# A change to a kernel

A Trainium2 kernel in raw Bass. Each change is traced through the code before it is run; then its result is given, and at the end why.

## The inputs

The reference program's inputs, by name, type and shape:

~~~text
x: float32 [12500, 128]
src: int32 [200000]
dst: int32 [200000]
edge_type_4: int32 [200000]
node_type_3: int32 [12500]
L0_gnn_W_in: float32 [3, 128, 128]
L0_gnn_b_in: float32 [3, 128]
L0_gnn_Wk: float32 [2, 3, 128, 128]
L0_gnn_bk: float32 [2, 3, 128]
L0_gnn_Wq: float32 [2, 3, 128, 128]
L0_gnn_bq: float32 [2, 3, 128]
L0_gnn_Wv: float32 [2, 3, 128, 128]
L0_gnn_bv: float32 [2, 3, 128]
L0_gnn_Wa: float32 [2, 3, 128, 128]
L0_gnn_ba: float32 [2, 3, 128]
L0_gnn_a_rel: float32 [2, 4, 4, 32, 32]
L0_gnn_m_rel: float32 [2, 4, 4, 32, 32]
L0_gnn_mu: float32 [2, 4, 4]
L0_gnn_skip: float32 [2, 3]
~~~

## The kernel

This version passes the check below. Parts that the changes do not touch are left out, as marked.

~~~python
from contextlib import ExitStack
import concourse.bass as bass
from concourse import mybir
F32 = mybir.dt.float32
BF16 = mybir.dt.bfloat16
I32 = mybir.dt.int32
ALU = mybir.AluOpType
ACT = mybir.ActivationFunctionType
AX = mybir.AxisListType
N, E, D = 12500, 200000, 128
H, DH, LAYERS, TYPES, RELS = 4, 32, 2, 3, 4
P = 128
TILES = -(-N // P)
NP = TILES * P
SPB, SPG = 32, 4
# ... lines 16 to 18 left out
SK = STEPS // P
EPAD = SK * P * P
EP, EF = 125, E // 125
HW = DH + 1
AW = H * HW
SLOTS = 3
BANK = 512
BIG = 1e38
EPS = 1e-5
FAR = 20000.0
WHY = "computed on the chip from the step number and clamped by construction"
class Phase:
    def __init__(self, nc, tag):
        self.nc, self.tag, self.stack = nc, tag, ExitStack()
        self.semaphores = []
        self.stack.callback(self.clear_semaphores)
    def clear_semaphores(self):
        if self.semaphores:
            self.nc.clear_and_free_semaphores(self.semaphores)
            self.nc.all_engine_barrier()
    def sb(self, name, shape, dtype=F32):
        return self.stack.enter_context(self.nc.sbuf_tensor(f"{self.tag}_{name}", shape, dtype))
    def ps(self, name, shape, dtype=F32):
        return self.stack.enter_context(self.nc.psum_tensor(f"{self.tag}_{name}", shape, dtype))
    def sem(self, name):
        self.semaphores.append(self.nc.alloc_semaphore(f"{self.tag}_{name}"))
        return self.semaphores[-1]
def dram_ap(ap, offset, pattern):
    return bass.AP(tensor=ap.tensor, offset=offset, ap=pattern)
def edge_plan(nc, dram, const):
    ph = Phase(nc, "plan")
    with ph.stack:
        sb, sem = ph.sb, ph.sem
# ... lines 52 to 56 left out
        type_i, type_f = sb("type_i", [100, N // 100], I32), sb("type_f", [100, N // 100])
# ... lines 58 to 66 left out
        tile_of, tile_base, is_first = sb("tile_of", [P, SK]), sb("tile_base", [P, SK]), sb("is_first", [P, SK])
# ... lines 68 to 72 left out
        before, link = sb("before", [P, SK, P]), sb("link", [P, SK, P])
        whole, link_next = sb("whole", [P, SK]), sb("link_next", [P, SK])
# ... lines 75 to 79 left out
        s_load, s_type, s_flat, s_last = sem("s_load"), sem("s_type"), sem("s_flat"), sem("s_last")
        s_set, s_io, s_v, s_cnt, s_gather = sem("s_set"), sem("s_io"), sem("s_v"), sem("s_cnt"), sem("s_gather")
        s_key, s_before, s_link, s_next, s_t, s_tc, s_out = (
            sem(n) for n in ("s_key", "s_before", "s_link", "s_next", "s_t", "s_tc", "s_out"))
        mark = {}
        def by_step(ap):
            return ap.rearrange("(k p) -> p k", p=P)
        with nc.Block() as block:
            @block.vector
            def _(dve):
                count = [0]
                def then(instruction):
                    count[0] += 1
                    instruction.then_inc(s_v, 1)
                    dve.wait_ge(s_v, count[0])
# ... lines 95 to 162 left out
            def _(pool):
                pool.memset(const["ident"][:, :], 0.0).then_inc(s_set, 1)
                pool.memset(const["ones"][:, :], 1.0).then_inc(s_set, 1)
                pool.memset(const["zero16"][:, :], 0.0).then_inc(s_set, 1)
                pool.memset(zeros[:, :], 0.0).then_inc(s_set, 1)
                pool.memset(big_row[:, :], -BIG).then_inc(s_set, 1)
                pool.memset(tail_row[:, :], 0.0).then_inc(s_set, 1)
                pool.memset(tail_dst[:, :], FAR).then_inc(s_set, 1)
                pool.iota(tile_i[:, :], [[1, TILES]], base=0, channel_multiplier=0).then_inc(s_io, 1)
                pool.iota(tile_slot_i[:, :], [[0, -(-TILES // SLOTS)], [1, SLOTS]], base=0, channel_multiplier=0).then_inc(s_io, 1)
                pool.iota(step_i[:, :], [[P, SK]], base=0, channel_multiplier=1).then_inc(s_io, 1)
                pool.iota(column_i[:, :], [[1, P]], base=0, channel_multiplier=0).then_inc(s_io, 1)
                pool.iota(const["row_i"][:, :], [[1, 1]], base=0, channel_multiplier=1).then_inc(s_io, 1)
                pool.memset(const["sums"][:, TILES + 1, :], 0.0)
                pool.wait_ge(s_set, 7)
                pool.affine_select(out=const["ident"][:, :], in_=const["ident"][:, :], compare_op=ALU.not_equal,
                                   fill=1.0, base=0, pattern=[[-1, P]], channel_multiplier=1).then_inc(s_set, 1)
                pool.wait_ge(s_flat, 64)
                pool.wait_ge(s_v, mark["chunk"])
                for k in range(SK):
                    for to, table in ((rows, dram["edge_row"]), (dsts, dram["edge_dst"])):
                        pool.indirect_dma_start(
                            to[:, k, :], None, table,
                            bass.IndirectOffsetOnAxis(ap=chunk_i[:, k:k + 1], axis=0)).then_inc(s_gather, 16)
            @block.sync
            def _(sp):
# ... lines 189 to 222 left out
            def _(pe):
                pe.wait_ge(s_set, 8)
                pe.wait_ge(s_v, mark["count"])
                pe.matmul(count_ps[:, :], const["ones"][:, :], chunks_before[:, :], start=True, stop=True).then_inc(s_cnt, 1)
                pe.wait_ge(s_gather, 16 * 2 * SK)
                pe.wait_ge(s_v, mark["key"])
                for k in range(SK):
                    for m, what in ((0, rows), (1, local)):
                        if k:
                            pe.wait_ge(s_tc, 2 * (k - 1) + m + 1)
                        pe.transpose(turn_ps[:, m, 0:P], what[:, k, :], const["ident"][:, :]).then_inc(s_t, 1)
def at_least(engine, semaphore, value):
    if not isinstance(value, int) or value > 0:
        engine.wait_ge(semaphore, value)
def node_phase(nc, dram, const, layer):
    from_x, ends = layer == 0, layer == LAYERS
    ph = Phase(nc, f"node{layer}")
    with ph.stack:
        sb, ps, sem = ph.sb, ph.ps, ph.sem
        q, sums = const["q"], const["sums"]
        w1, b1 = sb("w1", [P, TYPES, P]), sb("b1", [TYPES, P])
        if not from_x:
            skip_all, skip_col, stay = sb("skip_all", [P, TYPES]), sb("skip_col", [TYPES, 1]), sb("stay", [TYPES, P])
            weight, recip = sb("weight", [P, H]), sb("recip", [P, 2, H])
            mean_v, g = sb("mean_v", [P, 2, P]), sb("g", [P, 2, P])
            h_old, stayed = sb("h_old", [P, 2, P]), sb("stayed", [P, P])
# ... lines 249 to 255 left out
        else:
            summed, stats, moment = sb("summed", [P, P]), sb("stats", [P, 6]), sb("moment", [P, 2])
            moments = sb("moments", [P, TILES, 2])
            spread, rstd = sb("spread", [P, TILES]), sb("rstd", [P, TILES])
        x = sb("x", [P, 2, P])
        types, types3, onehot = sb("types", [P, 2, P]), sb("types3", [TYPES, 2, P]), sb("onehot", [TYPES, 2, P])
# ... lines 262 to 264 left out
        s_w, s_wv, s_ws, s_z, s_chain, s_out, s_pause, s_aggr = (
            sem(n) for n in ("s_w", "s_wv", "s_ws", "s_z", "s_chain", "s_out", "s_pause", "s_aggr"))
        s_in, s_hst, s_tst = ([sem(f"{n}{u}") for u in range(2)] for n in ("s_in", "s_hst", "s_tst"))
        s_mean, s_g, s_x, s_it, s_h, s_stay, s_hs, s_ht = (
            sem(n) for n in ("s_mean", "s_g", "s_x", "s_it", "s_h", "s_stay", "s_hs", "s_ht"))
        s_qkv, s_kv, s_tab, s_tk, s_tv, s_y, s_norm = (
            sem(n) for n in ("s_qkv", "s_kv", "s_tab", "s_tk", "s_tv", "s_y", "s_norm"))
        mark = {}
        loads = 3 if from_x or not ends else 4
        table_out = None if ends else dram["table"][layer].rearrange("(r n) c -> n r c", r=RELS)
        def over_tiles(engine, turn):
            turn((0, 0, 0), None)
            for i in (1, 2, 3):
                turn((i, i % 2, i // 2), (i - 1, (i - 1) % 2, (i - 1) // 2))
            with engine.Fori(2, TILES // 2) as k:
                turn((k * 2, 0, k), (k * 2 - 1, 1, k - 1))
                turn((k * 2 + 1, 1, k), (k * 2, 0, k))
            turn(None, (TILES - 1, 1, TILES // 2 - 1))
        def is_tile(i, number):
            return isinstance(i, int) and i == number
        with nc.Block() as block:
            @block.vector
            def _(dve):
                count = [0]
                def then(instruction):
                    count[0] += 1
                    instruction.then_inc(s_wv, 1)
                    dve.wait_ge(s_wv, count[0])
# ... lines 293 to 307 left out
                    then(dve.tensor_scalar(stay[:, :], const["ones"][0:TYPES, :], skip_col[:, :], None, ALU.mult))
                    then(dve.tensor_scalar(stay[:, :], stay[:, :], -1.0, 1.0, ALU.mult, ALU.add))
                mark["weights"] = count[0]
                def mean(i, u):
                    at_least(dve, s_g, i - 1)
                    one = sums[:, bass.ds(i + 1, 1), :].rearrange("p o (h c) -> p (o h) c", c=HW)
# ... lines 314 to 349 left out
                def second_half(i, u, k):
                    if ends:
                        dve.wait_ge(s_y, i + 1)
                        at_least(dve, s_norm, i * 4)
                        dve.tensor_tensor(summed[:, :], k_ps[:, 0:P], x[:, u, :], ALU.add).then_inc(s_norm, 1)
                        dve.wait_ge(s_norm, i * 4 + 1)
                        dve.tensor_copy(q[:, bass.ds(i, 1), :].rearrange("p o c -> p (o c)"), summed[:, :]).then_inc(s_norm, 1)
                        dve.bn_stats(stats[:, :], summed[:, :]).then_inc(s_norm, 1)
                        dve.wait_ge(s_norm, i * 4 + 3)
                        dve.sem_inc(s_pause, 1)
                        dve.bn_aggr(moment[:, :], stats[:, :]).then_inc(s_aggr, 1)
                        dve.wait_ge(s_aggr, i + 1)
                        dve.tensor_copy(moments[:, bass.ds(i, 1), :].rearrange("p o c -> p (o c)"), moment[:, :]).then_inc(s_norm, 1)
# ... lines 363 to 366 left out
                def turn(new, old):
                    if new:
                        first_half(*new)
                    if old:
                        second_half(*old)
                over_tiles(dve, turn)
                if ends:
                    done = TILES * 4
                    dve.wait_ge(s_norm, done)
                    dve.tensor_scalar(spread[:, :], moments[:, :, 1], EPS, None, ALU.add).then_inc(s_norm, 1)
                    dve.wait_ge(s_z, 1)
                    dve.reciprocal(rstd[:, :], rstd[:, :]).then_inc(s_norm, 1)
                    dve.wait_ge(s_norm, done + 2)
                    with dve.Fori(0, TILES) as i:
                        one = q[:, bass.ds(i, 1), :].rearrange("p o c -> p (o c)")
                        dve.tensor_scalar(one, one, moments[:, bass.ds(i, 1), 0:1].rearrange("p o c -> p (o c)"),
                                          rstd[:, bass.ds(i, 1)], ALU.subtract, ALU.mult).then_inc(s_norm, 1)
            @block.scalar
            def _(act):
                if not from_x:
                    act.wait_ge(s_w, mark_loads(from_x, ends))
                    act.activation(skip_all[:, :], skip_all[:, :], ACT.Sigmoid)
                    act.activation(skip_col[:, :], skip_col[:, :], ACT.Sigmoid).then_inc(s_ws, 1)
                def gelu(i, u):
                    act.wait_ge(s_mean, i + 1)
                    at_least(act, s_x, i - 1)
                    act.activation(g[:, u, :], mean_v[:, u, :], ACT.Gelu_apprx_tanh).then_inc(s_g, 1)
                def turn(new, old):
                    if old and not ends:
                        i, u, k = old
                        act.wait_ge(s_qkv, i + 1)
                        act.activation(q[:, bass.ds(i, 1), :].rearrange("p o c -> p (o c)"), qkv_ps[:, 0:P], ACT.Copy)
                        at_least(act, s_tab, i)
                        act.activation(kv_t[:, :], qkv_ps[:, P:3 * P], ACT.Copy).then_inc(s_kv, 1)
                    if new and from_x:
                        i, u, k = new
                        act.wait_ge(s_h, i + 1)
                        at_least(act, s_ht, i - 1)
                        at_least(act, s_hst[u], k * 16)
                        act.activation(h[:, u, :], h_ps[:, 0:P], ACT.Copy).then_inc(s_hs, 1)
                    if new and not from_x:
                        i, u, k = new
                        if is_tile(i, 0):
                            gelu(0, 0)
                        gelu(i + 1, 1 - u)
                    if old and not ends:
                        i, u, k = old
                        act.wait_ge(s_tab, i + 1)
                        at_least(act, s_tst[u], k * 16)
                        act.activation(table[:, u, :, P:2 * P], v_ps[:, :].rearrange("p (r c) -> p r c", c=P),
                                       ACT.Copy).then_inc(s_tv, 1)
                over_tiles(act, turn)
                if ends:
                    act.wait_ge(s_norm, TILES * 4 + 1)
                    act.activation(rstd[:, :], spread[:, :], ACT.Sqrt).then_inc(s_z, 1)
            @block.sync
            def _(sp):
                w_name, b_name = ("W_in", "b_in") if from_x else ("Wa", "ba")
                pick = (lambda name: dram[name]) if from_x else (lambda name: dram[name][layer - 1])
                to_in = lambda ap: ap.rearrange("t i o -> i t o")
                sp.dma_start(w1[:, :, :], to_in(pick(w_name))).then_inc(s_w, 16)
                sp.dma_start(b1[:, :], pick(b_name)).then_inc(s_w, 16)
                if not from_x:
                    skip = dram["skip"][layer - 1]
                    sp.dma_start(skip_all[:, :], skip.unsqueeze(0).broadcast_to([P, TYPES])).then_inc(s_w, 16)
                    sp.dma_start(skip_col[:, :], skip.unsqueeze(1), allow_slow_non_contiguous=True).then_inc(s_w, 16)
                if not ends:
                    for to, bias, name in ((wq, bq, "q"), (wk, bk, "k"), (wv, bv, "v")):
                        sp.dma_start(to[:, :, :], to_in(dram["W" + name][layer])).then_inc(s_w, 16)
                        sp.dma_start(bias[:, :], dram["b" + name][layer]).then_inc(s_w, 16)
                    sp.dma_start(mu[:, :], dram["mu"][layer].rearrange("r h -> (r h)").unsqueeze(0).broadcast_to(
                        [P, RELS * H])).then_inc(s_w, 16)
                    sp.wait_ge(s_wv, mark["cleared"])
                    for to, name in ((ak, "a_rel"), (am, "m_rel")):
                        for hd in range(H):
                            part = slice(hd * DH, (hd + 1) * DH)
                            sp.dma_start(to[part, :, part], dram[name][layer][:, hd, :, :].rearrange(
                                "r d e -> d r e")).then_inc(s_w, 16)
                def loads_of(i, u, k):
# ... lines 446 to 448 left out
                    sp.dma_start(types[:, u, :], row.broadcast_to([P, P])).then_inc(s_in[u], 16)
                    sp.dma_start(types3[:, u, :], row.broadcast_to([TYPES, P])).then_inc(s_in[u], 16)
                    if from_x or ends:
                        if isinstance(i, int) and i == TILES - 1:
                            sp.dma_start(x[0:N - i * P, u, :], dram["x"][i * P:N, :]).then_inc(s_in[u], 16)
                        else:
                            sp.dma_start(x[:, u, :], dram["x"][at, :]).then_inc(s_in[u], 16)
                    if not from_x:
                        sp.dma_start(h_old[:, u, :], dram["h_t"][layer - 1][:, at]).then_inc(s_in[u], 16)
                def stores_of(i, u, k):
# ... lines 459 to 461 left out
                    sp.dma_start(dram["h_t"][layer][:, bass.ds(i * P, P)], h[:, u, :]).then_inc(s_hst[u], 16)
                    sp.wait_ge(s_tk, i + 1)
                    sp.wait_ge(s_tv, i + 1)
                    sp.dma_start(table_out[bass.ds(i * P, P), :, :], table[:, u, :, :]).then_inc(s_tst[u], 16)
# ... lines 466 to 475 left out
                for i in (TILES - 2, TILES - 1):
                    stores_of(i, i % 2, k)
                if ends:
                    full = TILES - 1
                    sp.wait_ge(s_norm, TILES * 4 + 2 + TILES)
                    sp.dma_start(dram["out"][0:full * P, :].rearrange("(m p) c -> p m c", p=P), q[:, 0:full, :]).then_inc(s_out, 16)
                    sp.dma_start(dram["out"][full * P:N, :], q[0:N - full * P, full, :]).then_inc(s_out, 16)
                    sp.wait_ge(s_out, 32)
                else:
                    for u in range(2):
                        sp.wait_ge(s_hst[u], 16 * (TILES // 2))
                        sp.wait_ge(s_tst[u], 16 * (TILES // 2))
            @block.tensor
            def _(pe):
                ident = const["ident"]
                pe.wait_ge(s_w, mark_loads(from_x, ends))
                pe.wait_ge(s_wv, mark["weights"])
                def turn_inputs(i, u, k):
                    if from_x:
                        pe.wait_ge(s_in[u], (k + 1) * (16 * loads))
                    else:
                        pe.wait_ge(s_g, i + 1)
                    at_least(pe, s_it, i)
                    pe.transpose(in_ps[:, 0:P], (x if from_x else g)[:, u, :], ident[:, :]).then_inc(s_x, 1)
                def linear(i, u):
                    pe.wait_ge(s_it, i + 1)
                    at_least(pe, s_hs, i)
                    if not from_x:
                        pe.matmul(h_ps[:, P:2 * P], stay[:, :], onehot[:, u, :], start=True, stop=True)
                    for t in range(TYPES):
                        pe.matmul(h_ps[:, 0:P], w1[:, t, :], in_typed[:, t, :], start=t == 0, stop=False)
                    pe.matmul(h_ps[:, 0:P], b1[:, :], onehot[:, u, :], start=False, stop=True).then_inc(s_h, 1)
                def project(i, u):
                    if ends:
                        pe.wait_ge(s_hs, i + 1)
                        at_least(pe, s_norm, i * 4)
                        pe.transpose(k_ps[:, 0:P], h[:, u, :], ident[:, :]).then_inc(s_y, 1)
# ... lines 513 to 515 left out
                    for t in range(TYPES):
                        pe.matmul(qkv_ps[:, 0:P], h_typed[:, t, :], wq[:, t, :], start=t == 0, stop=False)
                    pe.matmul(qkv_ps[:, 0:P], onehot[:, u, :], bq[:, :], start=False, stop=True)
                    for at, w, b in ((P, wk, bk), (2 * P, wv, bv)):
                        for t in range(TYPES):
                            pe.matmul(qkv_ps[:, at:at + P], w[:, t, :], h_typed[:, t, :], start=t == 0, stop=False)
                        last = pe.matmul(qkv_ps[:, at:at + P], b[:, :], onehot[:, u, :], start=False, stop=True)
                    last.then_inc(s_qkv, 1)
                def relate(i, u):
                    if ends:
                        return
                    pe.wait_ge(s_kv, i + 1)
                    at_least(pe, s_tk, i)
                    at_least(pe, s_tv, i)
                    pe.matmul(k_ps[:, :], kv_t[:, 0:P], ak[:, :, :].rearrange("p r c -> p (r c)"), start=True, stop=True)
                    pe.matmul(v_ps[:, :], kv_t[:, P:2 * P], am[:, :, :].rearrange("p r c -> p (r c)"),
                              start=True, stop=True).then_inc(s_tab, 1)
                def turn(new, old):
                    if new:
                        turn_inputs(*new)
                    if old:
                        project(*old[:2])
                    if new:
                        linear(*new[:2])
                    if old:
                        relate(*old[:2])
# ... lines 542 to 547 stand in the diff
        sb, ps = ph.sb, ph.ps
        q, sums, ident, ident16 = (const[n] for n in ("q", "sums", "ident", "ident16"))
        gather_rows, local = sb("gather_rows", [P, 2, SPB], I32), sb("local", [P, 2, SPB], BF16)
        info_ahead, info_behind = sb("info_ahead", [1, 2, SPB], I32), sb("info_behind", [1, 2, 4, SPB], I32)
        links = sb("links", [P, P + 1])
        runs_fwd, runs_bwd = sb("runs_fwd", [1, H, SPB + 1]), sb("runs_bwd", [1, H, SPB + 1])
        kv = sb("kv", [P, 2, SPB, 2 * D])
        onehot = sb("onehot", [P, 2, SPB, P], BF16)
        spread = sb("spread", [P, 2, SPG, P])
        products = sb("products", [P, SPG, P])
        logits = sb("logits", [P, 2, H, SPB])
        scan_a, scan_b = sb("scan_a", [P, P]), sb("scan_b", [P, P])
        ends_fwd, ends_bwd = sb("ends_fwd", [1, H, SPB + 1]), sb("ends_bwd", [1, H, SPB + 1])
        carry_fwd, carry_bwd = sb("carry_fwd", [1, H, SPB + 1]), sb("carry_bwd", [1, H, SPB + 1])
        carry_rows, carry_cols = sb("carry_rows", [1, 2, P]), sb("carry_cols", [P, 2])
        first_max, drop, linked = sb("first_max", [1, H]), sb("drop", [1, H]), sb("linked", [1, 1])
        first_hot, first_cold = sb("first_hot", [1, P]), sb("first_cold", [1, P])
        below, exps = scan_a, scan_b
        keep_share = sb("keep_share", [1, H])
        weights = sb("weights", [P, H, SPB])
        scale, rescaled = sb("scale", [P, H]), sb("rescaled", [P, AW])
        hot32 = sb("hot32", [P, 2, SPG, P])
        weighted = sb("weighted", [P, 2, SPG, AW])
        slot_ps = ph.ps("slot_ps", [P, (SLOTS + 1) * BANK])
        q_ps = ph.ps("q_ps", [P, 2, SPG, P])
        turn_ps = ph.ps("turn_ps", [P, SPG, P], BF16)
        logit_ps = ph.ps("logit_ps", [P, BANK])
# ... lines 575 to 577 left out
        scale_ps = logit_ps[:, 3 * P + 4:3 * P + 4 + H]
        s_scan, s_pause = ph.sem("s_scan"), ph.sem("s_pause")
        s_plan, s_behind = ([ph.sem(f"{n}{u}") for u in range(2)] for n in ("s_plan", "s_behind"))
        s_kv = [[ph.sem(f"s_kv{u}_{g}") for g in range(GPB)] for u in range(2)]
        (s_set, s_hot, s_hot_t, s_spread, s_q, s_prod, s_logit, s_logit_t, s_ends, s_row, s_chain, s_carry, s_col,
         s_colcopy, s_half, s_below, s_exp, s_exp_t, s_weight, s_scaled, s_hot32, s_weighted, s_step, s_copied) = (
            ph.sem(n) for n in (
                "s_set", "s_hot", "s_hot_t", "s_spread", "s_q", "s_prod", "s_logit", "s_logit_t", "s_ends",
                "s_row", "s_chain", "s_carry", "s_col", "s_colcopy", "s_half", "s_below", "s_exp", "s_exp_t", "s_weight",
                "s_scaled", "s_hot32", "s_weighted", "s_step", "s_copied"))
        SUM_GROUPS = [[], [], [0, 1], [2], [3, 4], [5], [6], [7]]
        CHAIN = 5
        def bodies(engine, body):
# ... lines 591 to 593 left out
            with engine.Fori(2, BLOCKS // 2 - 1) as k:
# ... lines 595 to 599 left out
        def pick(engine, ap, high):
            return nc.values_load_multi_w_load_instructions(
                ap, engines=[engine.engine], min_val=0, max_val=high, skip_runtime_bounds_check_because=WHY)[1]
        def pause(engine):
            engine.sem_inc(s_pause, 1)
        with nc.Block() as block:
            @block.sync
            def _(sp):
                def rows_of(b, u):
                    steps = bass.ds(b * SPB, SPB)
                    at_least(sp, s_prod, (b - 1) * GPB)
                    at_least(sp, s_hot, (b - 1) * GPB)
                    sp.dma_start(gather_rows[:, u, :], dram["rows_t"][:, steps]).then_inc(s_plan[u], 16)
                    sp.dma_start(local[:, u, :], dram["local_t"][:, steps]).then_inc(s_plan[u], 16)
                    sp.dma_start(info_ahead[:, u, :], dram["info"][0, steps].unsqueeze(0)).then_inc(s_plan[u], 16)
                def sums_of(b, u):
                    steps = bass.ds(b * SPB, SPB)
                    at_least(sp, s_copied, (b - 1) * SPB)
                    at_least(sp, s_step, (b - 1) * SPB)
                    sp.dma_start(info_behind[:, u, :, :], dram["info"][1:5, steps].unsqueeze(0)).then_inc(s_behind[u], 16)
                def links_of(b):
                    steps = bass.ds(b * SPB, SPB)
                    at_least(sp, s_below, b)
                    for hd in range(H):
                        sp.dma_start(links[hd * SPB:(hd + 1) * SPB, :], dram_ap(
                            dram["link"], b * (SPB * P), [[P, SPB], [1, P + 1]])).then_inc(s_scan, 16)
                    for to, name, at in ((runs_fwd, "run_fwd", 1), (runs_bwd, "run_bwd", 0)):
                        sp.dma_start(to[:, :, at:at + SPB], dram[name][steps].unsqueeze(0).unsqueeze(0).broadcast_to(
                            [1, H, SPB])).then_inc(s_scan, 16)
                rows_of(0, 0)
                rows_of(1, 1)
                sums_of(0, 0)
                sp.wait_ge(s_set, 4)
                links_of(0)
                with sp.Fori(1, BLOCKS // 2) as k:
                    for u in range(2):
                        rows_of(k * 2 + u, u)
                        sums_of(k * 2 + (u - 1), 1 - u)
                        links_of(k * 2 + (u - 1))
                sums_of(BLOCKS - 1, 1)
                links_of(BLOCKS - 1)
            @block.gpsimd
            def _(pool):
                def body(b, u, k, ahead, behind):
                    if not ahead:
                        return
                    for g in range(GPB):
                        if g == 0:
                            pool.wait_ge(s_plan[u], (k + 1) * 48)
                        at_least(pool, s_weighted, (b - 2) * GPB + (g + 1))
                        pause(pool)
                        for j in range(SPG):
                            s = g * SPG + j
                            pool.indirect_dma_start(kv[:, u, s, :], None, dram["table"][layer],
                                                    bass.IndirectOffsetOnAxis(ap=gather_rows[:, u, s:s + 1], axis=0)
                                                    ).then_inc(s_kv[u][g], 16)
                bodies(pool, body)
            @block.vector
            def _(dve):
                for to in (ends_fwd[:, :, 0:1], ends_bwd[:, :, SPB:SPB + 1], runs_fwd[:, :, 0:1],
                           runs_bwd[:, :, SPB:SPB + 1]):
                    dve.memset(to, -BIG).then_inc(s_set, 1)
                def one_hot(b, u, k, g):
# ... lines 663 to 667 left out
                    dve.tensor_tensor(onehot[:, u, g * SPG:(g + 1) * SPG, :], const["column16"][:, :].unsqueeze(1).broadcast_to(shape),
                                      local[:, u, g * SPG:(g + 1) * SPG].unsqueeze(2).broadcast_to(shape),
                                      ALU.is_equal).then_inc(s_hot, 1)
                def multiply(b, u, k, g):
# ... lines 672 to 674 left out
                    dve.tensor_tensor(products[:, :, :], q_ps[:, g % 2, :, :], kv[:, u, g * SPG:(g + 1) * SPG, 0:D],
                                      ALU.mult).then_inc(s_prod, 1)
                def add_up(b, u, k, g):
# ... lines 678 to 680 left out
                    dve.tensor_reduce(logits[:, u, :, g * SPG:(g + 1) * SPG].rearrange("p h s -> p s h"),
                                      products[:, :, :].rearrange("p s (h c) -> p s h c", c=DH),
                                      AX.X, ALU.add).then_inc(s_logit, 1)
                def row_ends(b, w, kw):
                    dve.wait_ge(s_scan, b * (16 * (H + 2)))
# ... lines 686 to 688 left out
                    dve.tensor_tensor_scan(scan_b[:, ::-1], links[:, 1:P + 1][:, ::-1], logit_ps[:, 0:P][:, ::-1], -BIG,
                                           ALU.add, ALU.max).then_inc(s_ends, 1)
                def carries(b, w, kw):
                    base = (b - 1) * CHAIN
                    at = [0]
                    def then(*instructions):
                        at[0] += 1
                        instructions[-1].then_inc(s_chain, 1)
                        dve.wait_ge(s_chain, base + at[0])
# ... lines 698 to 719 left out
                def maxima(b, w):
# ... lines 721 to 723 left out
                    dve.tensor_tensor_scan(scan_a[:, :], links[:, 0:P], logit_ps[:, 0:P], carry_cols[:, 0:1],
                                           ALU.add, ALU.max).then_inc(s_half, 1)
                    dve.wait_ge(s_half, b * 2 - 1)
                    dve.tensor_tensor_scan(scan_b[:, ::-1], links[:, 1:P + 1][:, ::-1], scan_a[:, ::-1], carry_cols[:, 1:2],
                                           ALU.add, ALU.max).then_inc(s_half, 1)
                    dve.wait_ge(s_half, b * 2)
                    dve.tensor_tensor(below[:, :], logit_ps[:, 0:P], scan_b[:, :], ALU.subtract).then_inc(s_below, 1)
                def back_to_edges(b, slot):
                    dve.wait_ge(s_exp_t, b)
                    dve.tensor_copy(weights[:, :, :], exp_ps.rearrange("p (h s) -> p h s", h=H)).then_inc(s_weight, 1)
                    dve.tensor_copy(scale[:, :], scale_ps).then_inc(s_weight, 1)
                    dve.wait_ge(s_weight, b * 2)
                    at_least(dve, s_step, (b - 1) * SPB)
                    dve.tensor_tensor(rescaled[:, :].rearrange("p (h c) -> p h c", c=HW),
                                      slot_ps[:, bass.ds(slot, AW)].rearrange("p (h c) -> p h c", c=HW),
                                      scale[:, :].unsqueeze(2).broadcast_to([P, H, HW]), ALU.mult).then_inc(s_scaled, 1)
                def weigh(b, w, c):
                    done = (b - 1) * GPB + c
                    if c == 0:
                        dve.wait_ge(s_weight, b * 2)
                    at_least(dve, s_step, (done - 1) * SPG)
                    steps = slice(c * SPG, (c + 1) * SPG)
                    to = weighted[:, c % 2, :, :].rearrange("p s (h c) -> p s h c", c=HW)
                    share = weights[:, :, steps].rearrange("p h s -> p s h")
                    dve.tensor_tensor(to[:, :, :, 0:DH], kv[:, w, steps, D:2 * D].rearrange("p s (h c) -> p s h c", c=DH),
                                      share.unsqueeze(3).broadcast_to([P, SPG, H, DH]), ALU.mult)
                    dve.tensor_copy(to[:, :, :, DH], share).then_inc(s_weighted, 1)
# ... lines 751 to 780 left out
            def _(act):
                def spread_copy(b, u, k, g):
                    act.wait_ge(s_hot_t, b * GPB + (g + 1))
                    at_least(act, s_q, b * GPB + (g - 1))
                    act.activation(spread[:, g % 2, :, :], turn_ps[:, :, :], ACT.Copy).then_inc(s_spread, 1)
                def widen(b, w, c):
                    done = (b - 1) * GPB + c
                    at_least(act, s_step, (done - 1) * SPG)
                    act.activation(hot32[:, c % 2, :, :], onehot[:, w, c * SPG:(c + 1) * SPG, :], ACT.Copy).then_inc(s_hot32, 1)
                def keep_finished(b, w, kw, c):
                    others = pick(act, info_behind[0:1, w, 2, c * SPG:(c + 1) * SPG], (SLOTS - 1) * BANK)
                    places = pick(act, info_behind[0:1, w, 3, c * SPG:(c + 1) * SPG], (TILES - 1) * AW)
                    for j, (other, place) in enumerate(zip(others, places)):
# ... lines 794 to 796 left out
                        act.activation(sums[:, :, :].rearrange("p t c -> p (t c)")[:, bass.ds(place, AW)],
                                       slot_ps[:, bass.ds(other, AW)], ACT.Copy).then_inc(s_copied, 1)
                def body(b, u, k, ahead, behind):
                    w, kw = 1 - u, k if u else k - 1
                    for g in range(GPB):
                        if behind and g == 1:
# ... lines 803 to 808 left out
                            act.activation(keep_share[:, :], drop[:, :], ACT.Exp, scale=linked[:, :]).then_inc(s_exp, 1)
# ... lines 810 to 824 left out
            def _(pe):
# ... lines 826 to 856 left out
                def body(b, u, k, ahead, behind):
                    w, kw = 1 - u, k if u else k - 1
                    for g in range(GPB):
                        if behind and g == 0:
                            pe.wait_ge(s_logit, b * GPB)
                            at_least(pe, s_weight, (b - 1) * 2)
                            pe.transpose(logit_ps[:, 0:P], logits[:, w, :, :].rearrange("p h s -> p (h s)"),
                                         ident[:, :]).then_inc(s_logit_t, 1)
                        if ahead:
# ... lines 866 to 868 left out
                            elif not (isinstance(b, int) and b == BLOCKS - 1):
# ... lines 870 to 872 left out
                        if g == 0:
                            pe.wait_ge(s_ends, b)
                            at_least(pe, s_chain, (b - 1) * CHAIN)
                            pe.transpose(row_ps[:, 0:P], scan_a[:, P - 1:P], ident[:, :])
                            pe.transpose(row_ps[:, P:2 * P], scan_b[:, 0:1], ident[:, :]).then_inc(s_row, 1)
# ... lines 878 to 880 left out
                            pe.transpose(col_ps[:, 0:1], carry_rows[:, 0, :], ident[0:1, 0:1])
                            pe.transpose(col_ps[:, 1:2], carry_rows[:, 1, :], ident[0:1, 0:1]).then_inc(s_col, 1)
                        if g == 1:
                            pe.wait_ge(s_exp, b)
                            at_least(pe, s_weight, (b - 1) * 2)
                            pe.transpose(exp_ps, exps[:, :], ident[:, :])
                            pe.matmul(scale_ps, first_hot[:, :], keep_share[:, :], start=True, stop=False)
                            pe.matmul(scale_ps, first_cold[:, :], const["ones"][0:1, 0:H], start=False,
# ... lines 889 to 891 left out
                            slot, = pick(pe, info_behind[0:1, w, 0, 0:1], (SLOTS - 1) * BANK)
                            pe.wait_ge(s_scaled, b)
                            at_least(pe, s_copied, (b - 1) * SPB)
                            pe.matmul(slot_ps[:, bass.ds(slot, AW)], ident[:, :], rescaled[:, :], start=True, stop=True)
# ... lines 896 to 899 left out
def build_program(nc, args, out):
    def scratch(name, shape, dtype=F32):
        return nc.dram_tensor(f"scratch_{name}", shape, dtype).ap()
    dram = {
# ... lines 904 to 906 left out
        "type_f": scratch("type_f", [NP]), "key": scratch("key", [1 + STEPS * P]),
        "link": scratch("link", [(STEPS + 1) * P]), "run_fwd": scratch("run_fwd", [STEPS]),
        "run_bwd": scratch("run_bwd", [STEPS]), "info": scratch("info", [5, STEPS], I32),
        "rows_t": scratch("rows_t", [P, STEPS], I32), "local_t": scratch("local_t", [P, STEPS], BF16),
        "h_t": scratch("h_t", [2, P, NP]),
        "table": [scratch(f"table{layer}", [RELS * NP, 2 * D]) for layer in range(LAYERS)],
    }
    dram["edge_row_flat"] = dram["edge_row"].rearrange("c e -> (c e)")
    dram["edge_dst_flat"] = dram["edge_dst"].rearrange("c e -> (c e)")
    for short in ("W_in", "b_in", "Wk", "bk", "Wq", "bq", "Wv", "bv", "Wa", "ba", "a_rel", "m_rel", "mu", "skip"):
        dram[short] = args[f"L0_gnn_{short}"]
    keep = Phase(nc, "keep")
    with keep.stack:
        const = {
            "ident": keep.sb("ident", [P, P]), "ident16": keep.sb("ident16", [P, P], BF16),
            "ones": keep.sb("ones", [P, P]), "zero16": keep.sb("zero16", [32, AW], BF16),
            "column16": keep.sb("column16", [P, P], BF16),
            "q": keep.sb("q", [P, TILES, D]), "sums": keep.sb("sums", [P, TILES + 2, AW]),
            "row_i": keep.sb("row_i", [P, 1], I32), "row": keep.sb("row", [P, 1]),
        }
        edge_plan(nc, dram, const)
# ... lines 928 to 934 stand in the diff
def kernel(**inputs):
    import numpy as _np
    import concourse.bacc as _bacc
    from concourse import mybir as _mybir
    from concourse.bass_utils import run_bass_kernel_spmd as _run
    nc = _bacc.Bacc("TRN2", target_bir_lowering=False, num_devices=1)
    arrays, args = {}, {}
    for name in _INS:
        a = _np.ascontiguousarray(inputs[name])
        arrays[f"in_{name}_dram"] = a
        args[name] = nc.dram_tensor(f"in_{name}_dram", a.shape, _mybir.dt.from_np(a.dtype), kind="ExternalInput").ap()
    out = nc.dram_tensor("out_0_dram", (N, D), _mybir.dt.float32, kind="ExternalOutput").ap()
    build_program(nc, args, out)
    r = _run(nc, [arrays], core_ids=[0])
    return r.results[0]["out_0_dram"]
~~~

## The check

Each version is built for the chip and then run in the instruction-level simulator with its race detector on. The run must end, and the outputs must be finite and agree with the reference within bounds. A version can fail by a data race, a semaphore race, a deadlock, NaN or inf, wrong values, a read of memory that it has not written, or a refusal by the build. The simulator fills memory that was never written with NaN and refuses most reads of bytes that still belong to an earlier tile.

## Change 1, to the kernel above

~~~diff
--- before.py
+++ after.py
@@ -542,6 +542,210 @@
                 over_tiles(pe, turn)
 def mark_loads(from_x, ends):
     return 16 * (2 + (0 if from_x else 2) + (0 if ends else 7 + 2 * H))
+def final_phase(nc, dram, const):
+    ph = Phase(nc, "final")
+    with ph.stack:
+        sb, ps, sem = ph.sb, ph.ps, ph.sem
+        q, sums, ident = const["q"], const["sums"], const["ident"]
+        PIECES = 7
+        PT = TILES // PIECES
+        w, b = sb("w", [P, TYPES, P]), sb("b", [1, TYPES, P])
+        skip_all, stay_all = sb("skip_all", [P, TYPES]), sb("stay_all", [P, TYPES])
+        type_rows, mask, stay = sb("type_rows", [TILES, P]), sb("mask", [P, TYPES, TILES]), sb("stay", [P, TILES])
+        h_old, h_tile = sb("h_old", [P, NP]), sb("h_tile", [P, 2, P])
+        weight, recip = sb("weight", [P, H]), sb("recip", [P, H])
+        mean_v, g, g_t = sb("mean_v", [P, 2, P]), sb("g", [P, 2, P]), sb("g_t", [P, 2, P])
+        part = sb("part", [P, P])
+        stats = sb("stats", [P, TILES, 6])
+        both, apart, mean, spread, rstd, shift = (sb(n, [P, TILES]) for n in (
+            "both", "apart", "mean", "spread", "rstd", "shift"))
+        g_ps, old_ps, out_ps = ([ps(f"{n}{u}", [P, BANK]) for u in range(2)] for n in ("g_ps", "old_ps", "out_ps"))
+        s_w, s_v, s_skip, s_rows, s_type = (sem(n) for n in ("s_w", "s_v", "s_skip", "s_rows", "s_type"))
+        s_piece = [sem(f"s_piece{c}") for c in range(PIECES)]
+        s_loaded, s_tile, s_weight, s_recip, s_mean, s_g, s_gt = (
+            sem(n) for n in ("s_loaded", "s_tile", "s_weight", "s_recip", "s_mean", "s_g", "s_gt"))
+        s_turned, s_old, s_lin, s_part, s_stats, s_root = (
+            sem(n) for n in ("s_turned", "s_old", "s_lin", "s_part", "s_stats", "s_root"))
+        s_end_dve, s_end_act, s_out = sem("s_end_dve"), sem("s_end_act"), sem("s_out")
+        mark = {}
+        HALF = TILES // 2
+        def over_tiles(engine, turn):
+            turn(0, 0)
+            turn(1, 1)
+            with engine.Fori(1, TILES // 2 - 2) as k:
+                turn(k * 2, 0)
+                turn(k * 2 + 1, 1)
+            for i in range(TILES - 4, TILES):
+                turn(i, i % 2)
+        def beyond(i):
+            return isinstance(i, int) and i >= TILES
+        def tile_of(buffer, i):
+            return buffer[:, bass.ds(i, 1), :].rearrange("p o c -> p (o c)")
+        with nc.Block() as block:
+            @block.vector
+            def _(dve):
+                count = [0]
+                def then(instruction):
+                    count[0] += 1
+                    instruction.then_inc(s_v, 1)
+                    dve.wait_ge(s_v, count[0])
+                def weigh(i):
+                    if not beyond(i):
+                        at_least(dve, s_recip, i)
+                        one = sums[:, bass.ds(i + 1, 1), :].rearrange("p o (h c) -> p (o h) c", c=HW)
+                        dve.tensor_scalar(weight[:, :], one[:, :, DH], 1e-16, None, ALU.add).then_inc(s_weight, 1)
+                def invert(i):
+                    if not beyond(i):
+                        dve.wait_ge(s_weight, i + 1)
+                        at_least(dve, s_mean, i)
+                        dve.reciprocal(recip[:, :], weight[:, :]).then_inc(s_recip, 1)
+                def divide(i, u):
+                    if not beyond(i):
+                        one = sums[:, bass.ds(i + 1, 1), :].rearrange("p o (h c) -> p (o h) c", c=HW)
+                        dve.wait_ge(s_recip, i + 1)
+                        at_least(dve, s_g, i - 1)
+                        dve.tensor_tensor(mean_v[:, u, :].rearrange("p (h c) -> p h c", c=DH), one[:, :, 0:DH],
+                                          recip[:, :].unsqueeze(2).broadcast_to([P, H, DH]), ALU.mult).then_inc(s_mean, 1)
+                def pick(i, u, t, to, added):
+                    dve.scalar_tensor_tensor(out=to, in0=out_ps[u][:, t * P:(t + 1) * P], scalar=mask[:, t, bass.ds(i, 1)],
+                                             in1=added, op0=ALU.mult, op1=ALU.add).then_inc(s_part, 1)
+                def turn(i, u):
+                    dve.wait_ge(s_lin, i + 1)
+                    dve.wait_ge(s_old, i + 1)
+                    dve.wait_ge(s_loaded, i + 1)
+                    at_least(dve, s_part, i * 4)
+                    pick(i, u, 0, part[:, :], tile_of(q, i))
+                    if not (isinstance(i, int) and i == 0):
+                        dve.bn_stats(stats[:, bass.ds(i - 1, 1), :].rearrange("p o c -> p (o c)"),
+                                     tile_of(q, i - 1)).then_inc(s_stats, 1)
+                    dve.wait_ge(s_part, i * 4 + 1)
+                    pick(i, u, 1, part[:, :], part[:, :])
+                    weigh(i + 3)
+                    dve.wait_ge(s_part, i * 4 + 2)
+                    pick(i, u, 2, part[:, :], part[:, :])
+                    invert(i + 3)
+                    dve.wait_ge(s_part, i * 4 + 3)
+                    dve.scalar_tensor_tensor(out=tile_of(q, i), in0=old_ps[u][:, 0:P], scalar=stay[:, bass.ds(i, 1)],
+                                             in1=part[:, :], op0=ALU.mult, op1=ALU.add).then_inc(s_part, 1)
+                    divide(i + 3, 1 - u)
+                for i in range(3):
+                    weigh(i)
+                    invert(i)
+                    divide(i, i % 2)
+                dve.wait_ge(s_skip, 1)
+                for t in range(TYPES):
+                    then(dve.tensor_scalar(w[:, t, :], w[:, t, :], skip_all[:, t:t + 1], None, ALU.mult))
+                    then(dve.tensor_scalar(b[:, t, :], b[:, t, :], skip_all[0:1, t:t + 1], None, ALU.mult))
+                then(dve.tensor_scalar(stay_all[:, :], skip_all[:, :], -1.0, 1.0, ALU.mult, ALU.add))
+                dve.wait_ge(s_type, 1)
+                for t in range(TYPES):
+                    then(dve.tensor_scalar(mask[:, t, :], out_ps[1][:, 0:TILES], float(t), None, ALU.is_equal))
+                mark["types"] = count[0]
+                then(dve.tensor_scalar(stay[:, :], mask[:, 0, :], stay_all[:, 0:1], None, ALU.mult))
+                for t in (1, 2):
+                    then(dve.scalar_tensor_tensor(out=stay[:, :], in0=mask[:, t, :], scalar=stay_all[:, t:t + 1],
+                                                  in1=stay[:, :], op0=ALU.mult, op1=ALU.add))
+                over_tiles(dve, turn)
+                dve.wait_ge(s_part, TILES * 4)
+                dve.bn_stats(stats[:, TILES - 1, :], q[:, TILES - 1, :]).then_inc(s_stats, 1)
+                dve.wait_ge(s_stats, TILES)
+                dve.tensor_tensor(both[:, :], stats[:, :, 1], stats[:, :, 4], ALU.add)
+                dve.tensor_tensor(apart[:, :], stats[:, :, 1], stats[:, :, 4], ALU.subtract)
+                then(dve.tensor_tensor(spread[:, :], stats[:, :, 2], stats[:, :, 5], ALU.add))
+                dve.tensor_scalar(mean[:, :], both[:, :], 0.5, None, ALU.mult)
+                then(dve.scalar_tensor_tensor(out=apart[:, :], in0=apart[:, :], scalar=0.25, in1=apart[:, :],
+                                              op0=ALU.mult, op1=ALU.mult))
+                then(dve.scalar_tensor_tensor(out=spread[:, :], in0=spread[:, :], scalar=1.0 / D, in1=apart[:, :],
+                                              op0=ALU.mult, op1=ALU.add))
+                then(dve.tensor_scalar(spread[:, :], spread[:, :], EPS, None, ALU.add))
+                mark["spread"] = count[0]
+                dve.wait_ge(s_root, 1)
+                then(dve.reciprocal(rstd[:, :], rstd[:, :]))
+                then(dve.scalar_tensor_tensor(out=shift[:, :], in0=mean[:, :], scalar=-1.0, in1=rstd[:, :],
+                                              op0=ALU.mult, op1=ALU.mult))
+                mark["shift"] = count[0]
+                with dve.Fori(0, HALF) as i:
+                    dve.tensor_scalar(tile_of(q, i), tile_of(q, i), rstd[:, bass.ds(i, 1)], shift[:, bass.ds(i, 1)],
+                                      ALU.mult, ALU.add).then_inc(s_end_dve, 1)
+            @block.scalar
+            def _(act):
+                def gelu(i, u):
+                    if not beyond(i):
+                        act.wait_ge(s_mean, i + 1)
+                        at_least(act, s_turned, i - 1)
+                        act.activation(g[:, u, :], mean_v[:, u, :], ACT.Gelu_apprx_tanh).then_inc(s_g, 1)
+                def turn(i, u):
+                    act.wait_ge(s_turned, i + 1)
+                    at_least(act, s_lin, i - 1)
+                    act.activation(g_t[:, u, :], g_ps[u][:, 0:P], ACT.Copy).then_inc(s_gt, 1)
+                    gelu(i + 2, u)
+                act.wait_ge(s_w, 48)
+                act.activation(skip_all[:, :], skip_all[:, :], ACT.Sigmoid).then_inc(s_skip, 1)
+                gelu(0, 0)
+                gelu(1, 1)
+                over_tiles(act, turn)
+                act.wait_ge(s_v, mark["spread"])
+                act.activation(rstd[:, :], spread[:, :], ACT.Sqrt).then_inc(s_root, 1)
+                act.wait_ge(s_v, mark["shift"])
+                with act.Fori(HALF, TILES) as i:
+                    act.activation(tile_of(q, i), tile_of(q, i), ACT.Identity, bias=shift[:, bass.ds(i, 1)],
+                                   scale=rstd[:, bass.ds(i, 1)]).then_inc(s_end_act, 1)
+            @block.gpsimd
+            def _(pool):
+                def turn(i, u):
+                    pool.wait_ge(s_loaded, i + 1)
+                    at_least(pool, s_old, i - 1)
+                    pool.tensor_copy(h_tile[:, u, :], h_old[:, bass.ds(i * P, P)]).then_inc(s_tile, 1)
+                over_tiles(pool, turn)
+            @block.sync
+            def _(sp):
+                sp.dma_start(w[:, :, :], dram["Wa"][LAYERS - 1].rearrange("t i o -> i t o")).then_inc(s_w, 16)
+                sp.dma_start(b[:, :, :], dram["ba"][LAYERS - 1].unsqueeze(0)).then_inc(s_w, 16)
+                sp.dma_start(skip_all[:, :], dram["skip"][LAYERS - 1].unsqueeze(0).broadcast_to([P, TYPES])).then_inc(s_w, 16)
+                sp.dma_start(type_rows[:, :], dram["type_f"].rearrange("(m p) -> m p", p=P)).then_inc(s_rows, 16)
+                for c in range(PIECES):
+                    first, whole = c * PT, min((c + 1) * PT, N // P)
+                    sp.dma_start(h_old[:, first * P:(c + 1) * PT * P],
+                                 dram["h_t"][LAYERS - 1][:, first * P:(c + 1) * PT * P]).then_inc(s_piece[c], 16)
+                    sp.dma_start(q[:, first:whole, :],
+                                 dram["x"][first * P:whole * P, :].rearrange("(m p) c -> p m c", p=P)).then_inc(s_piece[c], 16)
+                sp.dma_start(q[0:N % P, TILES - 1, :], dram["x"][N - N % P:N, :]).then_inc(s_piece[PIECES - 1], 16)
+                for c in range(PIECES):
+                    sp.wait_ge(s_piece[c], 48 if c == PIECES - 1 else 32)
+                    sp.sem_inc(s_loaded, PT)
+                step = -(-HALF // 4)
+                for first in range(0, HALF, step):
+                    for base, s_end in ((0, s_end_dve), (HALF, s_end_act)):
+                        start, stop = base + first, base + min(first + step, HALF)
+                        sp.wait_ge(s_end, stop - base)
+                        whole = min(stop, N // P)
+                        sp.dma_start(dram["out"][start * P:whole * P, :].rearrange("(m p) c -> p m c", p=P),
+                                     q[:, start:whole, :]).then_inc(s_out, 16)
+                sp.dma_start(dram["out"][N - N % P:N, :], q[0:N % P, TILES - 1, :]).then_inc(s_out, 16)
+                sp.wait_ge(s_out, 16 * (2 * len(range(0, HALF, step)) + 1))
+            @block.tensor
+            def _(pe):
+                def turn_inputs(i, u):
+                    if not beyond(i):
+                        pe.wait_ge(s_tile, i + 1)
+                        at_least(pe, s_part, (i - 1) * 4)
+                        pe.transpose(old_ps[u][:, 0:P], h_tile[:, u, :], ident[:, :]).then_inc(s_old, 1)
+                        pe.wait_ge(s_g, i + 1)
+                        at_least(pe, s_gt, i - 1)
+                        pe.transpose(g_ps[u][:, 0:P], g[:, u, :], ident[:, :]).then_inc(s_turned, 1)
+                def turn(i, u):
+                    turn_inputs(i + 1, 1 - u)
+                    pe.wait_ge(s_gt, i + 1)
+                    at_least(pe, s_part, (i - 1) * 4)
+                    pe.matmul(out_ps[u][:, 0:TYPES * P], g_t[:, u, :], w[:, :, :].rearrange("p t c -> p (t c)"),
+                              start=True, stop=False)
+                    pe.matmul(out_ps[u][:, 0:TYPES * P], const["ones"][0:1, :], b[:, :, :].rearrange("p t c -> p (t c)"),
+                              start=False, stop=True).then_inc(s_lin, 1)
+                pe.wait_ge(s_rows, 16)
+                pe.transpose(out_ps[1][:, 0:TILES], type_rows[:, :], ident[0:TILES, 0:TILES]).then_inc(s_type, 1)
+                turn_inputs(0, 0)
+                pe.wait_ge(s_v, mark["types"])
+                over_tiles(pe, turn)
 def edge_phase(nc, dram, const, layer):
     ph = Phase(nc, f"edge{layer}")
     with ph.stack:
@@ -928,7 +1132,7 @@
         for layer in range(LAYERS):
             node_phase(nc, dram, const, layer)
             edge_phase(nc, dram, const, layer)
-        node_phase(nc, dram, const, LAYERS)
+        final_phase(nc, dram, const)
 _INS = ["x", "src", "dst", "edge_type_4", "node_type_3", "L0_gnn_W_in", "L0_gnn_b_in", "L0_gnn_Wk", "L0_gnn_bk",
         "L0_gnn_Wq", "L0_gnn_bq", "L0_gnn_Wv", "L0_gnn_bv", "L0_gnn_Wa", "L0_gnn_ba", "L0_gnn_a_rel", "L0_gnn_m_rel",
         "L0_gnn_mu", "L0_gnn_skip"]
~~~

### Trace

1. Hunk 1 adds `final_phase`. It has new SBUF tiles (`w`, `b`, `mask`, `stay`, `h_old`, `h_tile`, `mean_v`, `g`, `g_t`, `part`, `stats`, and six [P, TILES] vectors). It has six PSUM tiles, `g_ps`, `old_ps` and `out_ps` with two of each. It has 28 semaphores and five engine programs. Hunk 2 replaces `node_phase(nc, dram, const, LAYERS)` by `final_phase`.

2. Sizes. TILES = 98, NP = 12544, HALF = 49, PT = 14, N // P = 97, N % P = 84. `q` takes 50176 B, `sums` 52800 B and `h_old` 50176 B; everything else is about 16 KB. The total is near 170 KB of about 208 KB. PSUM takes 6 × 2 KiB = 6 of 8 banks. The matmul output is 384 fp32 = 1536 B, inside one bank.

3. Loop cover. `over_tiles` gives 0 and 1, then `Fori(1, 47)` gives 2..93, then 94..97. The parities agree. Inside the loop i + 3 reaches at most 96. Among the integer turns, 95 + 3 = 98 is dropped by `beyond`, and so are the later ones in all three helpers. `turn_inputs(98)` is dropped on PE, and `gelu(98)` and `gelu(99)` on ACT.

4. Loads. `s_w` takes three DMAs and is waited on at the full 48. `s_piece[c]` takes 32, and 48 for c = 6, again the full totals, so no partial count is used. Then `sp.sem_inc(s_loaded, PT)` gives 14, 28, ..., 98 from one engine. Pool and DVE wait for i + 1. Tile 13 needs 14 (piece 0) and tile 14 needs 15 (piece 1).
Is `b` or `w` scaled before it lands? DVE waits `s_skip`, which follows ACT's `act.wait_ge(s_w, 48)`.

5. Does tile 97 read unwritten bytes? Piece 6 loads `q[:, 84:97]`, and the tail loads rows 0..83 of tile 97. Rows 84..127 keep what layer 1's `act.activation(q[:, bass.ds(i, 1), :]...)` wrote for every tile, so they are not unwritten. They feed per-partition operations only, and the store takes `q[0:84]`. `h_old` reads all NP columns of `h_t[1]`, which `stores_of` writes in full tiles. The writes of the `type_f` tail are among the left-out lines.

6. Start-up order. DVE runs weigh, invert and divide for 0..2. `divide(2)` waits `s_g` ≥ 1, which ACT gives after the weight loads and `s_mean` 1. DVE then waits `s_type`. PE gives it after `s_rows` alone, before any wait on DVE. The transpose goes from [98, 128] to [128, 98] with a 98-square identity, which is legal. It lands in `out_ps[1]`. Can matmul 1 overwrite it while the masks read it? `pe.wait_ge(s_v, mark["types"])` (6 + 1 + 3 = 10) precedes all matmuls, and it covers the scaled `w` and `b` too. `mark` is filled because the vector body stands first.

7. PE against its readers, tile 2 as the example. `turn_inputs(2, 0)` runs in turn 1 and waits `s_tile` 3. It waits `s_part` ≥ 4, where tile 0's fourth DVE instruction is the last reader of `old_ps[0]`. It waits `s_g` 3, and `s_gt` ≥ 1 for ACT's read of `g_ps[0]`. Matmul 2 waits `s_gt` 3 and `s_part` ≥ 4 for `out_ps[0]`. DVE reads tile i's banks while PE fills the other parity, so no bank is shared in time.

8. ACT. The `g_t[u]` write at turn 2 waits `s_lin` ≥ 1, matmul 0 being its reader. `gelu(i + 2, u)` waits `s_turned` ≥ i + 1, which means the transpose of `g[u]` for tile i is done. It also needs `s_mean` i + 3, made at the end of DVE turn i − 1 or in the prologue.

9. Is there a cycle? DVE turn i needs `s_lin` i + 1. That matmul follows PE `turn_inputs(i + 1)`, which needs `gelu(i + 1)` from ACT turn i − 1. That needs `s_mean` i + 2, from `divide(i + 1)` in DVE turn i − 2. `divide(i + 3)` needs `s_g` ≥ i + 2, the same gelu. Every edge points to an earlier turn. For Pool, `h_tile[u]` waits `s_old` ≥ i − 1, the transpose of tile i − 2. PE in turn i needs `s_tile` i + 2, so Pool needs `s_old` ≥ i, already issued in turn i − 1. The chain is free.

10. DVE within a turn. `part` is written after `s_part` ≥ 4i, and each later pick waits for 4i + 1, + 2 and + 3. The `bn_stats` of tile i − 1 runs after 4i, which includes that tile's final write. `weight` waits `s_recip` i, `recip` waits `s_mean` i, and `mean_v[u]` waits `s_g` i − 1, each guarding its previous reader. The Trainium skill page on VectorE warns that a same-engine read-after-write needs a semaphore; all of these have one. Each instruction has one PSUM tensor input, the other input being SBUF.

11. The tail. `s_stats` is 97 from the turns plus 1 = 98. `both` and `apart` carry no increment; the wait follows the later `spread` instruction's `s_v`. Is that enough? The skill's tensor-engine page says the VectorE queue is strict FIFO. The passing edge code also puts only the last instruction of a pair on the semaphore, as `weigh` does before `s_weighted`. `mean` is covered likewise by the following `then`. The in-place `apart` is elementwise at identical addresses.

12. Arithmetic. Columns 1, 2, 4 and 5 are taken as half means and half squared sums. With 64 elements each, variance = (M2a + M2b)/128 + ((a − b)/2)², as the code forms it, and the mean is half the sum. The Trainium skill does not give this layout; it is the natural one for a six-value result.
`stay` holds 1 − sigmoid by type. Weights and biases are scaled by sigmoid and selected by mask. `x` enters as `in1` of the first pick. `g_t` is [feature, node] and `w` is [in, t·out], so the output is [node, out]. This matches the replaced formula as far as printed.

13. Normalising. ACT's Sqrt waits `mark["spread"]`. The in-place reciprocal waits `s_root`. DVE takes tiles 0..48 and ACT takes 49..97 after `mark["shift"]`, so they are disjoint. Identity takes [P, 1] scale and bias, which the engine supports.

14. Stores. step = 13 and the stops are 13, 26, 39 and 49, with `stop - base` equal to the tiles finished. The last ACT range is 88..97 with the tail stored apart, after `s_end_act` 49. There are 8 + 1 DMAs and the wait is for 144, which is exact.

15. Weighing. The riskiest new accesses are the reuse of `out_ps[1]` for types, closed by `pe.wait_ge(s_v, mark["types"])`, and the unsignalled statistics, closed by the in-order `then`. What remains is the unprinted type encoding and tail, and the `bn_stats` layout. No fault was met, so a pass is forecast.

Verdict before the run: it passes the check (chance of passing: 82 in 100).

### Result

The version passed the check.

## Why change 1 passed

A near version failed with a semaphore race:

~~~text
SemaphoreRace: Activation (I-29879) waits for semaphore $100 final_s_w >= 48, which can be met by SP (I-30019) (incremented it to 16), SP (I-30020) (incremented it to 32), SP (I-30021) (incremented it to 48) and also by SP (I-30020) (incremented it to 32), SP (I-30021) (incremented it to 48), SP (I-30022) (incremented it to 64): on hardware the wait may pass after either.
~~~

From that version to this one:

~~~diff
--- before.py
+++ after.py
@@ -561,5 +561,5 @@
             "both", "apart", "mean", "spread", "rstd", "shift"))
         g_ps, old_ps, out_ps = ([ps(f"{n}{u}", [P, BANK]) for u in range(2)] for n in ("g_ps", "old_ps", "out_ps"))
-        s_w, s_v, s_skip, s_type = sem("s_w"), sem("s_v"), sem("s_skip"), sem("s_type")
+        s_w, s_v, s_skip, s_rows, s_type = (sem(n) for n in ("s_w", "s_v", "s_skip", "s_rows", "s_type"))
         s_piece = [sem(f"s_piece{c}") for c in range(PIECES)]
         s_loaded, s_tile, s_weight, s_recip, s_mean, s_g, s_gt = (
@@ -637,5 +637,4 @@
                     then(dve.tensor_scalar(w[:, t, :], w[:, t, :], skip_all[:, t:t + 1], None, ALU.mult))
                     then(dve.tensor_scalar(b[:, t, :], b[:, t, :], skip_all[0:1, t:t + 1], None, ALU.mult))
-                mark["weights"] = count[0]
                 then(dve.tensor_scalar(stay_all[:, :], skip_all[:, :], -1.0, 1.0, ALU.mult, ALU.add))
                 dve.wait_ge(s_type, 1)
@@ -704,5 +703,5 @@
                 sp.dma_start(b[:, :, :], dram["ba"][LAYERS - 1].unsqueeze(0)).then_inc(s_w, 16)
                 sp.dma_start(skip_all[:, :], dram["skip"][LAYERS - 1].unsqueeze(0).broadcast_to([P, TYPES])).then_inc(s_w, 16)
-                sp.dma_start(type_rows[:, :], dram["type_f"].rearrange("(m p) -> m p", p=P)).then_inc(s_w, 16)
+                sp.dma_start(type_rows[:, :], dram["type_f"].rearrange("(m p) -> m p", p=P)).then_inc(s_rows, 16)
                 for c in range(PIECES):
                     first, whole = c * PT, min((c + 1) * PT, N // P)
@@ -743,5 +742,5 @@
                     pe.matmul(out_ps[u][:, 0:TYPES * P], const["ones"][0:1, :], b[:, :, :].rearrange("p t c -> p (t c)"),
                               start=False, stop=True).then_inc(s_lin, 1)
-                pe.wait_ge(s_w, 64)
+                pe.wait_ge(s_rows, 16)
                 pe.transpose(out_ps[1][:, 0:TILES], type_rows[:, :], ident[0:TILES, 0:TILES]).then_inc(s_type, 1)
                 turn_inputs(0, 0)
~~~

The easiest place to break is the first ACT wait, `act.wait_ge(s_w, 48)`, which guards the in-place Sigmoid on `skip_all` and, through `s_skip`, DVE's scaling of `w` and `b`. In this version only three DMAs increment `s_w` (`w`, `b`, `skip_all`), so 48 is the full total and proves that all three landed. The `type_rows` load has its own `s_rows`, which PE awaits at its full 16.

In the near version `type_rows` also incremented `s_w`, and PE waited for 64 while ACT waited for 48. The message shows 48 being met either by SP I-30019, I-30020 and I-30021, or by I-30020, I-30021 and I-30022. By the order of the code, I-30022 is likely the `type_rows` load and I-30019 the `w` load. ACT and DVE could then go on with a load missing.

The deciding rule is that a wait on a semaphore shared by DMAs in flight proves all of them only at the full total. The message shows it, and the Trainium skill's DMA page agrees, since completion is not FIFO per issuing engine. The other load counts follow it: `s_piece[c]` is awaited at 32 or 48, and `sp.sem_inc(s_loaded, PT)` only follows that wait. `s_out` is awaited at 144, which is 9 DMAs of 16.

On a chip. No chip run of this version is shown, and a pass in the simulator leaves that open.

The trace in hindsight. The forecast was right. Step 4 decided it: "`s_w` takes three DMAs and is waited on at the full 48"; step 6 saw that PE waits on `s_rows` alone. Step 9 is false in "already issued in turn i−1": `s_old` reaches i with the transpose of tile i − 1, issued in PE turn i − 2. Its "Every edge points to an earlier turn" is false too: DVE turn i waits for the matmul of PE turn i, which waits for `s_gt` from ACT turn i, and PE turn i waits for Pool turn i + 1; those waits lead back to PE turns i − 1 and i − 2, so there is still no cycle. Step 10 is false in "Each instruction has one PSUM tensor input": only the four `scalar_tensor_tensor` do; `weigh`, `invert`, `divide` and `bn_stats` have none. Step 9's closing, "The chain is free", still holds. Step 12 guessed the `bn_stats` layout, and step 5 left the `type_f` tail to left-out lines; the pass settles both for the check. Step 15 named `out_ps[1]` and the unsignalled statistics as riskiest, not the `s_w` count.

To carry over. When a new phase issues several DMAs on one semaphore, list every increment and every wait on it, and check that each wait asks for the full total of the DMAs that can be in flight; a load with a different consumer that waits at a different count needs its own semaphore, unless its increment is ordered after the smaller wait or after the increments that this wait counts.
